# A change to a kernel

A Trainium2 kernel in Tile for eight cores. Each change is traced through the code before it is run; then its result is given, and at the end why.

## The inputs

The reference program's inputs, by name, type and shape, before any split over the cores:

~~~text
L0_attn_x: bfloat16 [8, 512, 128]
L0_ffn_gate_weight: bfloat16 [64, 128]
L0_ffn_e_bias: bfloat16 [64]
L0_ffn_w1: bfloat16 [64, 64, 128]
L0_ffn_w2: bfloat16 [64, 128, 64]
L0_ffn_w3: bfloat16 [64, 64, 128]
L0_ffn_shared_gate: bfloat16 [128, 128]
L0_ffn_shared_up: bfloat16 [128, 128]
L0_ffn_shared_down: bfloat16 [128, 128]
~~~

## The kernel

This version passes the check below.

~~~python
import ml_dtypes
import numpy as np
import concourse.bass as bass
from concourse import mybir
BF = mybir.dt.bfloat16
FP16 = mybir.dt.float16
F32 = mybir.dt.float32
ACT = mybir.ActivationFunctionType
ALU = mybir.AluOpType
AX = mybir.AxisListType
GROUPS = [list(range(8))]
def input_shard_spec():
    a = ("core_a", "core_b", "hbm")
    return {
        "L0_attn_x": (a, None, None),
        "L0_ffn_w1": (a, None, None),
        "L0_ffn_w2": (a, None, None),
        "L0_ffn_w3": (a, None, None),
    }
def kernel(tc, ins, outs):
    nc = tc.nc
    x, gate, ebias = ins["L0_attn_x"], ins["L0_ffn_gate_weight"], ins["L0_ffn_e_bias"]
    w1, w2, w3 = ins["L0_ffn_w1"], ins["L0_ffn_w2"], ins["L0_ffn_w3"]
    sg, su, sd = ins["L0_ffn_shared_gate"], ins["L0_ffn_shared_up"], ins["L0_ffn_shared_down"]
    out = outs[0]
    bf = ml_dtypes.bfloat16
    ident = np.eye(128, dtype=np.float32)
    p = np.arange(128)
    before = (p[:, None] < p[None, :]).astype(np.float32)
    cb_np = np.concatenate([before] * 3 + [before + ident] * 4, axis=1).astype(bf)
    tiny = np.broadcast_to(-(np.arange(64) + 1) * 1e-20, (128, 64)).astype(np.float32)
    hmask = (p[:, None] // 8 == np.arange(16)[None, :]).astype(np.float32)
    ca_np = np.concatenate([ident.astype(bf), hmask.view(bf), hmask.astype(bf)], axis=1)
    cf_np = np.concatenate([tiny, ident], axis=1).astype(np.float32)
    lt_np = -(np.arange(9)[None, :] < np.arange(8)[:, None]).astype(np.float32)
    lt_np[:, 8] = 128.5
    ca_d = nc.inline_tensor(ca_np, name="ca_tab")
    cb_d = nc.inline_tensor(cb_np, name="cb_tab")
    cf_d = nc.inline_tensor(cf_np, name="cf_tab")
    lt_d = nc.inline_tensor(lt_np, name="lt_tab")
    wk_d = [nc.dram_tensor(f"wk_dram{t}", [2, 32, 256], BF) for t in range(2)]
    xh_d = nc.dram_tensor("xh_dram", [16, 512, 8], BF)
    from contextlib import ExitStack
    BANK = 2048
    with ExitStack() as es:
        cp = es.enter_context(tc.sbuf_pool(name="const", bufs=1))
        wp = es.enter_context(tc.sbuf_pool(name="work", bufs=2))
        fb = es.enter_context(tc.sbuf_pool(name="fb", bufs=1))
        pp = es.enter_context(tc.psum_pool(name="pp", bufs=1))
        def ptile(shape, dt, tag, bank, bufs=1):
            return pp.tile(shape, dt, name=tag, tag=tag, offset=bank * BANK, bufs=bufs)
        def rt(shape, dt=F32):
            return ptile(shape, dt, f"rt{flip[0]}", 7 - flip[0])
        flip = [0]
        nmh = cp.tile([128, 1], F32, name="nmh")
        nc.gpsimd.memset(nmh[:], -0.5)
        euler = cp.tile([128, 1], F32, name="euler")
        nc.gpsimd.memset(euler[:], float(np.e))
        zero = cp.tile([128, 512], BF, name="zero")
        nc.vector.memset(zero[:], 0.0)
        def warm(n, width=512):
            pz = ptile([128, 512], F32, "po", 6)
            for _ in range(n):
                nc.tensor.matmul(pz[:, 0:width], zero[:, 0:128], zero[:, 0:width], start=True, stop=True)
        ones = cp.tile([128, 1], BF, name="ones")
        nc.gpsimd.memset(ones[:], 1.0)
        mean_w = cp.tile([128, 1], BF, name="mean_w")
        nc.gpsimd.memset(mean_w[:], 1.0 / 512)
        xm = cp.tile([128, 4, 16, 128], BF, name="xm")
        nc.vector.memset(xm[:, 0, 8:16], 0.0)
        nc.vector.memset(xm[:, 1], 0.0)
        nc.gpsimd.memset(xm[:, 2:4], 0.0)
        warm(5)
        ca = cp.tile([128, 176], BF, name="ca")
        nc.scalar.dma_start(out=ca[:], in_=ca_d[:, :])
        x_sb = cp.tile([128, 4, 128], BF, name="x_sb")
        nc.sync.dma_start(out=x_sb[:], in_=x[0].rearrange("(p k) d -> p k d", k=4))
        cf = cp.tile([128, 192], F32, name="cf")
        nc.sync.dma_start(out=cf[:], in_=cf_d[:, :])
        idb = ca[:, 0:128]
        hmb = ca[:, 160:176]
        hm = ca[:, 128:160].bitcast(F32)
        tiny_t, idf = cf[:, 0:64], cf[:, 64:192]
        graw = cp.tile([64, 128], BF, name="graw")
        nc.sync.dma_start(out=graw[:], in_=gate[:, :])
        w13raw = cp.tile([128, 2, 4, 128], BF, name="w13raw")
        w2raw = cp.tile([128, 8, 64], BF, name="w2raw")
        nc.sync.dma_start(out=w13raw[:, 0], in_=w1.rearrange("e f h -> (e f) h").rearrange("(q p) h -> p q h", p=128))
        nc.sync.dma_start(out=w13raw[:, 1], in_=w3.rearrange("e f h -> (e f) h").rearrange("(q p) h -> p q h", p=128))
        nc.sync.dma_start(out=w2raw[:], in_=w2.rearrange("e h f -> h e f"))
        eb_b = cp.tile([128, 64], BF, name="eb_b")
        nc.sync.dma_start(out=eb_b[:], in_=ebias[:].unsqueeze(0).broadcast_to([128, 64]))
        sraw = cp.tile([128, 3, 128], BF, name="sraw")
        nc.sync.dma_start(out=sraw[:, 0], in_=sg[:, :])
        nc.sync.dma_start(out=sraw[:, 1], in_=su[:, :])
        nc.sync.dma_start(out=sraw[:, 2], in_=sd[:, :])
        cb = cp.tile([128, 896], BF, name="cb")
        nc.sync.dma_start(out=cb[:], in_=cb_d[:, 0:896])
        ust = cb[:, 0:896]
        pid = nc.sync.partition_id()
        lt = cp.tile([64, 9], F32, name="lt")
        nc.sync.dma_start(out=lt[:], in_=lt_d[bass.ds(pid, 1), :].broadcast_to([64, 9]))
        xT = cp.tile([128, 512], BF, name="xT")
        pts2 = [ptile([128, 256], BF, "tt", 4, 2) for _ in range(2)]
        for k in range(4):
            nc.tensor.transpose(pts2[k // 2][:, (k % 2) * 128 : (k % 2 + 1) * 128], x_sb[:, k], idb)
        pmu = rt([128, 1])
        for k in range(4):
            nc.tensor.matmul(pmu[:], x_sb[:, k], mean_w[:], start=(k == 0), stop=(k == 3))
        nc.vector.tensor_copy(xT[:, 0:256], pts2[0][:])
        nc.scalar.copy(xT[:, 256:512], pts2[1][:])
        wbc = cp.tile([128, 2, 32, 256], BF, name="wbc")
        spare = wbc[:].rearrange("p t j c -> p (t j c)").rearrange("p (a b) -> p a b", b=512)
        xsq = spare[:, 31]
        nc.scalar.activation(xsq, xT[:], ACT.Square)
        def mask(eng, s, h):
            eng.tensor_scalar(xm[:, s, h], xT[:, s * 128 : (s + 1) * 128], hm[:, h : h + 1], None, ALU.mult)
        for h in list(range(8, 16)) + list(range(8)):
            s0 = 0 if h >= 8 else 1
            nc.sync.dma_start(
                out=xm[8 * h : 8 * h + 8, s0:4, h],
                in_=xT[8 * h : 8 * h + 8, s0 * 128 : 512].rearrange("p (s t) -> p s t", t=128),
            )
        for h in range(2):
            mask(nc.vector, 0, h)
        warm(2)
        musum = cp.tile([128, 1], F32, name="musum")
        muf = cp.tile([128, 16], F32, name="muf")
        mub = cp.tile([128, 2, 16], BF, name="mub")
        nc.vector.tensor_copy(musum[:], pmu[:])
        nc.vector.tensor_scalar(muf[:], hm, musum[:], None, ALU.mult)
        nc.vector.tensor_copy(mub[:, 0], muf[:])
        nc.vector.tensor_tensor(mub[:, 1], muf[:], mub[:, 0], ALU.subtract)
        mu2 = cp.tile([128, 16], BF, name="mu2")
        nc.gpsimd.tensor_tensor(mu2[:], mub[:, 0], mub[:, 0], ALU.mult)
        for h in range(2, 8):
            mask(nc.vector, 0, h)
        scr = spare[:, 24:30].bitcast(F32).rearrange("p (c a) b -> p c (a b)", a=2)
        sco, prd, slow = scr[:, 0], scr[:, 1], scr[:, 2].rearrange("p (s d) -> p s d", s=4)
        bad = cp.tile([128, 64], BF, name="bad")
        badr = cp.tile([128, 1], BF, name="badr")
        c156 = cp.tile([128, 128], BF, name="c156")
        nc.gpsimd.memset(c156[:], 156.0)
        flag = cp.tile([128, 1], mybir.dt.int32, name="flag")
        nc.gpsimd.memset(slow, 0.0)
        mone = cp.tile([128, 1], F32, name="mone")
        nc.gpsimd.memset(mone[:], -1.0)
        def range_check(pnrm):
            for k in range(4):
                nc.tensor.matmul(pnrm[:, k], xsq[:, k * 128 : (k + 1) * 128], hmb, start=True, stop=False)
                nc.tensor.matmul(pnrm[:, k], c156[:], mu2[:], start=False, stop=True)
            nc.vector.tensor_scalar(bad[:], pnrm[:].rearrange("p k h -> p (k h)"), 75.0, 0.0, ALU.is_gt, ALU.add, accum_out=badr[:])
        def range_flag():
            pf = rt([128, 1])
            nc.tensor.matmul(pf[:], c156[:], badr[:], start=True, stop=True)
            nc.vector.tensor_copy(flag[:], pf[:])
        def slow_attention():
            rv = nc.gpsimd.value_load(flag[0:1, 0:1], min_val=0, max_val=156 * 128 * 64)
            with tc.If(rv > 0):
                g = nc.gpsimd
                kb = spare[:, 0:8].rearrange("p a (b d) -> p (a b) d", d=8)
                kc = spare[:, 8:24].bitcast(F32).rearrange("p (d a) b -> p d (a b)", a=2)
                def tree(v, n, op):
                    while n > 1:
                        n //= 2
                        if op == ALU.add:
                            g.tensor_tensor(v[..., 0:n], v[..., 0:n], v[..., n : 2 * n], ALU.add)
                        else:
                            g.tensor_tensor(v[..., 0:n], v[..., 0:n], v[..., n : 2 * n], ALU.subtract)
                            g.tensor_scalar(v[..., 0:n], v[..., 0:n], 0.0, None, ALU.max)
                            g.tensor_tensor(v[..., 0:n], v[..., 0:n], v[..., n : 2 * n], ALU.add)
                g.dma_start(out=xh_d.rearrange("h (k p) d -> p k h d", p=128)[:, 0], in_=x_sb[:, 0].rearrange("p (h d) -> p h d", d=8))
                for k in range(1, 4):
                    g.dma_start(out=xh_d.rearrange("h (k p) d -> p k h d", p=128)[:, k], in_=x_sb[:, k].rearrange("p (h d) -> p h d", d=8))
                for h in range(16):
                    g.dma_start(out=kb, in_=xh_d[h : h + 1].broadcast_to([128, 512, 8]))
                    km = fb.tile([128, 8], F32, name="km")
                    g.tensor_copy(kc, kb.rearrange("p k d -> p d k"))
                    tree(kc, 512, ALU.add)
                    g.tensor_scalar(km[:], kc[:, :, 0], 1.0 / 512, None, ALU.mult)
                    g.tensor_tensor(kc, kb.rearrange("p k d -> p d k"), km[:].unsqueeze(2).broadcast_to([128, 8, 512]), ALU.subtract)
                    q = fb.tile([128, 8], F32, name="q")
                    o8 = fb.tile([128, 8], F32, name="o8")
                    for s in range(4):
                        g.tensor_tensor(q[:], x_sb[:, s, h * 8 : h * 8 + 8], km[:], ALU.subtract)
                        g.tensor_scalar(sco, kc[:, 0], q[:, 0:1], None, ALU.mult)
                        for d in range(1, 8):
                            g.tensor_scalar(prd, kc[:, d], q[:, d : d + 1], None, ALU.mult)
                            g.tensor_tensor(sco, sco, prd, ALU.add)
                        g.tensor_copy(prd, sco)
                        tree(prd, 512, ALU.max)
                        g.tensor_scalar(sco, sco, prd[:, 0:1], -87.0, ALU.subtract, ALU.max)
                        g.tensor_tensor(sco, euler[:].broadcast_to([128, 512]), sco, ALU.pow)
                        for d in range(8):
                            g.tensor_tensor(prd, sco, kb[:, :, d], ALU.mult)
                            tree(prd, 512, ALU.add)
                            g.tensor_copy(o8[:, d : d + 1], prd[:, 0:1])
                        tree(sco, 512, ALU.add)
                        g.tensor_tensor(sco[:, 0:1], sco[:, 0:1], mone[:], ALU.pow)
                        g.tensor_scalar(slow[:, s, h * 8 : h * 8 + 8], o8[:], sco[:, 0:1], None, ALU.mult)
        V = cp.tile([128, 64, 9], FP16, name="V")
        ck = cp.tile([128, 64], F32, name="ck")
        PE = {mybir.EngineType.PE}
        def prep_values():
            pkey = rt([128, 4, 16])
            for k in range(4):
                for c in range(2):
                    nc.tensor.matmul(pkey[:, k], xT[:, k * 128 : (k + 1) * 128], mub[:, c], start=(c == 0), stop=(c == 1))
            pnrm = ptile([128, 4, 16], F32, "tt", 4, 2)
            nc.scalar.activation(ck[:], pkey[:].rearrange("p k h -> p (k h)"), ACT.Exp, scale=-1.0)
            nc.vector.tensor_copy(V[:, :, 8], ck[:])
            nc.vector.tensor_tensor(
                V[:, :, 0:8],
                x_sb[:].rearrange("p k (h d) -> p (k h) d", d=8),
                ck[:].unsqueeze(2).broadcast_to([128, 64, 8]),
                ALU.mult,
            )
            range_check(pnrm)
        wmine = cp.tile([128, 3, 512], BF, name="wmine")
        wall = cp.tile([128, 8, 3, 512], BF, name="wall")
        sT = cp.tile([128, 3, 128], BF, name="sT")
        gT = cp.tile([128, 64], F32, name="gT")
        ebp = cp.tile([128, 64], F32, name="ebp")
        def prep_weights():
            for m in range(3):
                ptw = rt([128, 512], BF)
                for q in range(4):
                    src = w13raw[:, m, q] if m < 2 else w2raw[:].rearrange("p e f -> p (e f)")[:, q * 128 : (q + 1) * 128]
                    nc.tensor.transpose(ptw[:, q * 128 : (q + 1) * 128], src, idb)
                    if q == 1:
                        yield
                nc.vector.tensor_copy(wmine[:, m], ptw[:])
                yield
            pts = rt([128, 512], BF)
            for m in range(3):
                nc.tensor.transpose(pts[:, m * 128 : (m + 1) * 128], sraw[:, m], idb)
            nc.tensor.transpose(pts[:, 384:448], graw[:], idb[0:64, 0:64])
            yield
            nc.vector.tensor_copy(sT[:], pts[:, 0:384].rearrange("p (a b) -> p a b", a=3))
            nc.vector.tensor_copy(gT[:], pts[:, 384:448])
            nc.vector.tensor_scalar(ebp[:], eb_b[:], 0.5, None, ALU.add)
            yield
            with tc.collective(replica_groups=GROUPS, shared_outs=[wall[:]], sems=1) as cc:
                (recv,) = cc.sems
                cc.remote_dma_broadcast_einops(
                    wall[:].rearrange("p r m f -> p r (m f)"),
                    wmine[:].rearrange("p m f -> p (m f)"),
                    remote_sem=recv,
                    repeat="R p f -> S p R f",
                )
                yield
                cc.wait_inc(recv, 16, acquire=[wall[:]])
            yield
        x1 = cp.tile([128, 4, 128], F32, name="x1")
        x1T = cp.tile([128, 512], BF, name="x1T")
        Msel = cp.tile([128, 4, 64], BF, name="Msel")
        wTs = cp.tile([64, 512], F32, name="wTs")
        estash = cp.tile([128, 6, 16, 128], BF, name="estash")
        stash_ix = {(1, 0): 0, (2, 0): 1, (3, 0): 2, (2, 1): 3, (3, 1): 4, (3, 2): 5}
        def ln_stats(src):
            st = wp.tile([128, 6], F32, name="st")
            nc.vector.bn_stats(st[:], src)
            return ln_rest(st)
        def ln_rest(st):
            mv = wp.tile([128, 2], F32, name="mv", bufs=3)
            nc.vector.bn_aggr(mv[:], st[:])
            ve = wp.tile([128, 1], F32, name="ve")
            rs = wp.tile([128, 1], F32, name="rs", bufs=3)
            nc.gpsimd.tensor_scalar(ve[:], mv[:, 1:2], 1.0, 1e-5, ALU.mult, ALU.add)
            nc.gpsimd.tensor_tensor(rs[:], ve[:], nmh[:], ALU.pow)
            return mv, rs
        def layernorm(dst, src):
            mv, rs = ln_stats(src)
            nc.vector.tensor_scalar(dst, src, mv[:, 0:1], rs[:], ALU.subtract, ALU.mult)
        units = [(s_, h0, nh) for s_, nh in ((0, 2), (1, 2), (2, 4), (3, 8)) for h0 in range(0, 16, nh)]
        def scores(s, h0, nh):
            nk = 4 - s
            w = nh * 128
            ps = ptile([128, 1024], F32, "S", 0, 2)
            for jj in range(nk):
                for c in range(0, w, 512):
                    c1 = min(w, c + 512)
                    nc.tensor.matmul(
                        ps[:, jj * w + c : jj * w + c1],
                        xT[:, (s + jj) * 128 : (s + jj + 1) * 128],
                        xm[:, s, h0 : h0 + nh].rearrange("p h t -> p (h t)")[:, c:c1],
                        start=True,
                        stop=True,
                    )
            es_t = wp.tile([128, 1024], BF, name="es_t", bufs=5)
            nc.scalar.activation(es_t[:, 0 : nk * w], ps[:, 0 : nk * w], ACT.Exp)
            return es_t
        def keep_transposed(s, h0, nh, es_t):
            nk = 4 - s
            if nk == 1:
                return
            ptt = ptile([128, nk - 1, nh, 128], BF, "tt", 4, 2)
            for jj in range(1, nk):
                for i in range(nh):
                    nc.tensor.transpose(ptt[:, jj - 1, i], es_t[:, (jj * nh + i) * 128 : (jj * nh + i + 1) * 128], idb)
            i0 = stash_ix[(s + 1, s)]
            nc.vector.tensor_copy(estash[:, i0 : i0 + nk - 1, h0 : h0 + nh], ptt[:])
        def pv(s, h0, nh, es_t, po, i0=0, i1=None):
            for i in range(i0, i1 or nh):
                h = h0 + i
                for j in range(4):
                    lhs = (
                        es_t[:, ((j - s) * nh + i) * 128 : ((j - s) * nh + i + 1) * 128]
                        if j >= s
                        else estash[:, stash_ix[(s, j)], h]
                    )
                    nc.tensor.matmul(po[:, h], lhs, V[:, j * 16 + h], start=(j == 0), stop=(j == 3))
        def route(s, po):
            rc = wp.tile([128, 16], F32, name="rc")
            nc.vector.reciprocal(rc[:], po[:, :, 8])
            yield None
            att = wp.tile([128, 128], F32, name="att")
            nc.vector.tensor_tensor(
                att[:].rearrange("p (h d) -> p h d", d=8),
                po[:, :, 0:8],
                rc[:].unsqueeze(2).broadcast_to([128, 16, 8]),
                ALU.mult,
            )
            yield None
            nc.vector.copy_predicated(att[:], flag[:].broadcast_to([128, 128]), slow[:, s])
            yield 0
            ys = wp.tile([128, 128], F32, name="ys", bufs=3)
            nc.vector.tensor_tensor(ys[:], att[:], x_sb[:, s], ALU.add)
            yield None
            st = wp.tile([128, 6], F32, name="st")
            nc.vector.bn_stats(st[:], ys[:])
            yield None
            mv, rs = ln_rest(st)
            yield 1
            nc.vector.tensor_scalar(x1[:, s], ys[:], mv[:, 0:1], rs[:], ALU.subtract, ALU.mult)
            yield 2
            p1 = ptile([128, 128], F32, "gu2", 2) if s == 1 else rt([128, 128])
            nc.tensor.transpose(p1[:], x1[:, s], idf)
            yield 3
            x1Tf = wp.tile([128, 128], F32, name="x1Tf")
            nc.scalar.copy(x1Tf[:], p1[:])
            if s < 2:
                nc.scalar.copy(x1T[:, s * 128 : (s + 1) * 128], p1[:])
            yield 4
            pl = ptile([128, 64], F32, "gu3", 3) if s == 1 else rt([128, 64])
            nc.tensor.matmul(pl[:], x1Tf[:], gT[:], start=True, stop=True)
            th = wp.tile([128, 64], F32, name="th", bufs=4)
            nc.scalar.activation(th[:], pl[:], ACT.Tanh, scale=0.5)
            yield 5
            sc = wp.tile([128, 64], F32, name="sc", bufs=4)
            nc.gpsimd.tensor_scalar(sc[:], th[:], 0.5, 0.5, ALU.mult, ALU.add)
            sfc = wp.tile([128, 64], F32, name="sfc", bufs=3)
            nc.vector.scalar_tensor_tensor(sfc[:], th[:], 0.5, ebp[:], ALU.mult, ALU.add)
            yield None
            m8 = wp.tile([128, 8, 8], F32, name="m8")
            for gidx in range(8):
                nc.vector.max(m8[:, gidx], sfc[:, gidx * 8 : (gidx + 1) * 8])
                yield None
            gs = wp.tile([128, 8], F32, name="gs")
            nc.vector.tensor_tensor(gs[:], m8[:, :, 0], m8[:, :, 1], ALU.add)
            yield None
            gm = wp.tile([128, 8], F32, name="gm")
            nc.vector.max(gm[:], gs[:])
            yield 6
            tmp = wp.tile([128, 64], F32, name="tmp", bufs=4)
            nc.vector.scalar_tensor_tensor(
                tmp[:].rearrange("p (a b) -> p a b", b=8),
                gs[:].unsqueeze(2).broadcast_to([128, 8, 8]),
                gm[:, 3:4],
                sfc[:].rearrange("p (a b) -> p a b", b=8),
                ALU.is_ge,
                ALU.mult,
            )
            yield None
            nc.vector.tensor_tensor(tmp[:], tmp[:], tiny_t, ALU.add)
            yield None
            t8 = wp.tile([128, 8], F32, name="t8", bufs=4)
            nc.vector.max(t8[:], tmp[:])
            yield None
            nc.vector.tensor_scalar(Msel[:, s], tmp[:], t8[:, 7:8], None, ALU.is_ge)
            yield 7
            wu = wp.tile([128, 64], F32, name="wu", bufs=4)
            den = wp.tile([128, 1], F32, name="den", bufs=4)
            nc.vector.scalar_tensor_tensor(wu[:], tmp[:], t8[:, 7:8], sc[:], ALU.is_ge, ALU.mult, accum_out=den[:])
            yield None
            nc.vector.tensor_scalar(den[:], den[:], 1e-20, 0.4, ALU.add, ALU.mult)
            yield None
            nc.vector.reciprocal(den[:], den[:])
            yield None
            (nc.gpsimd if s == 0 else nc.vector).tensor_scalar(wu[:], wu[:], den[:], None, ALU.mult)
            yield 8
            pw = rt([64, 128])
            nc.tensor.transpose(pw[:], wu[:], idf)
            if s >= 2:
                nc.gpsimd.tensor_copy(x1T[:, s * 128 : (s + 1) * 128], x1Tf[:])
            yield 9
            nc.scalar.copy(wTs[:, s * 128 : (s + 1) * 128], pw[:])
            yield 10
        def run(b, stage):
            flip[0] = 1 if b == 3 else 0 if b == 2 else flip[0]
            while done[b] < stage:
                got = next(R[b])
                if got is not None:
                    done[b] = got
        def seq(order):
            for b in map(int, order.replace(" ", "")):
                flip[0] = 1 if b == 3 and done[3] < 7 else 0
                got = next(R[b])
                if got is not None:
                    done[b] = got
        done = {}
        prs = cp.tile([128, 17, 2, 512], BF, name="prs")
        def wtile(j, m):
            return sT[:, m] if j == 32 else wall[:, j // 4, m, (j % 4) * 128 : (j % 4 + 1) * 128]
        ffn_units = [(q, t) for t in range(2) for q in range(17)]
        gu = {}
        def ffn_mm(k, fill=0):
            q, t = ffn_units[k]
            tok = slice(256 * t, 256 * t + 256)
            n = 2 if q < 16 else 1
            pair = []
            for m in range(2):
                bank = 4 + k % 2 if m == 0 else k % 4 if k < 26 else (k - 26) % 3
                pm = ptile([128, 2, 256], F32, f"gu{bank}", bank)
                for _ in range(fill * m):
                    nc.tensor.matmul(pm[:].rearrange("p a b -> p (a b)"), zero[:, 0:128], zero[:], start=True, stop=True)
                for i in range(n):
                    nc.tensor.matmul(pm[:, i], wtile(2 * q + i, m), x1T[:, tok], start=True, stop=True)
                pair.append(pm)
            gu[k] = pair
        halves = {}
        def ffn_silu(k):
            n = 2 if ffn_units[k][0] < 16 else 1
            sl = wp.tile([128, 2, 256], BF, name="sl", bufs=8)
            nc.scalar.activation(sl[:, 0:n], gu[k][0][:, 0:n], ACT.Silu)
            halves[k] = sl
        def ffn_up(k, kind):
            n = 2 if ffn_units[k][0] < 16 else 1
            pu = gu.pop(k)[1]
            if kind != "D":
                ub = wp.tile([128, 2, 256], BF, name="ub", bufs=6)
                nc.scalar.copy(ub[:, 0:n], pu[:, 0:n])
                pu = ub
            halves[k] = halves[k], pu, kind
        def ffn_act(k, kind):
            ffn_silu(k)
            ffn_up(k, kind)
        def ffn_mul(k):
            q, t = ffn_units[k]
            n = 2 if q < 16 else 1
            sl, pu, kind = halves.pop(k)
            (nc.gpsimd if kind == "P" else nc.vector).tensor_tensor(
                prs[:, q, 0:n, 256 * t : 256 * t + 256], pu[:, 0:n], sl[:, 0:n], ALU.mult
            )
        call = cp.tile([64, 9, 1], F32, name="call")
        nc.gpsimd.memset(call[:, 8], 1.0)
        warm_act = cp.tile([128, 1], F32, name="warm_act")
        pws = prep_weights()
        R = {}
        plan = {
            8: [(0, 0)], 9: [(0, 1)], 10: [(0, 2)], 11: [(0, 4)], 12: [(0, 5)], 13: [(0, 6)], 14: [(0, 7)], 15: [(0, 8)],
            16: [(1, 0)], 17: [(1, 1)], 18: [(1, 2), (0, 10)],
        }
        mixed = {mybir.EngineType.PE, mybir.EngineType.Activation, mybir.EngineType.DVE, mybir.EngineType.Pool}
        with tc.manual_schedule(engines=mixed):
            ets = {0: scores(*units[0])}
            ets[1] = scores(*units[1])
            prep_values()
            po = {}
            for n in range(21):
                if n == 5:
                    slow_attention()
                if n + 2 < len(units):
                    ets[n + 2] = scores(*units[n + 2])
                if n < len(units):
                    keep_transposed(*units[n], ets[n])
                if n > 0:
                    u = units[n - 1]
                    if u[1] == 0:
                        flip[0] = u[0] % 2
                        po[u[0]] = ptile([128, 16, 9], F32, f"po{flip[0]}", 6 + flip[0])
                    pv(*u, ets.pop(n - 1), po[u[0]])
                    if n == 1:
                        range_flag()
                    for _ in range({2: 1, 3: 1, 4: 1, 5: 1, 6: 1, 7: 1, 8: 2, 9: 1, 20: 1}.get(n, 0)):
                        next(pws)
                    if units[n][0] != u[0]:
                        R[u[0]], done[u[0]] = route(u[0], po[u[0]]), -1
                for b, stage in plan.get(n, []):
                    run(b, stage)
            def mm(*ks):
                for k in ks:
                    ffn_mm(k)
            flip[0] = 1
            po[3] = ptile([128, 16, 9], F32, "po1", 7)
            R[3], done[3] = route(3, po[3]), -1
            A, M = ffn_act, ffn_mul
            def keep_warm(n, bank):
                pz = ptile([128, 512], F32, f"gu{bank}", bank)
                nc.tensor.matmul(pz[:, 0:n], zero[:, 0:128], zero[:, 0:n], start=True, stop=True)
            pv(*units[20], ets[20], po[3], 0, 3)
            keep_warm(384, 0)
            seq("1")
            pv(*units[20], ets.pop(20), po[3], 3)
            keep_warm(320, 0)
            seq("11")
            nc.scalar.activation(warm_act[:], nmh[:], ACT.Silu)
            pv(*units[21], ets.pop(21), po[3])
            seq("2222 1 2121 3131313")
            mm(0, 1)
            keep_warm(512, 2)
            A(0, "P")
            seq("2")
            seq("2")
            seq("2")
            mm(2)
            ffn_silu(1)
            seq("2")
            ffn_up(1, "P")
            seq("313 11111 3 1 2")
            mm(3)
            seq("3")
            seq("3")
            ffn_silu(2)
            seq("3")
            ffn_mm(4, 1)
            ffn_up(2, "P")
            M(0)
            M(1)
            A(3, "P")
            mm(5)
            M(2)
            A(4, "P")
            seq("21212222 22 22 3 2323323323 33")
            pc = ptile([64, 512], F32, "po", 6)
            def cumsum(s):
                nc.tensor.matmul(pc[:], Msel[:, s], ust[:, 384 - 128 * s : 896 - 128 * s], start=(s == 0), stop=(s == 3))
            cumsum(0)
            cumsum(1)
            mm(6)
            M(3)
            A(5, "P")
            A(6, "D")
            seq("31313131 33")
            pn = ptile([64, 1], F32, "rt0", 7)
            for s in range(4):
                nc.tensor.matmul(pn[:], Msel[:, s], ones[:], start=(s == 0), stop=(s == 3))
            mm(7)
            cmine = cp.tile([64, 1], F32, name="cmine")
            nc.vector.tensor_copy(cmine[:], pn[:])
            with tc.collective(replica_groups=GROUPS, shared_outs=[call[:, 0:8]], sems=1) as cc:
                (recv,) = cc.sems
                cc.remote_dma_broadcast_einops(call[:, 0:8], cmine[:], remote_sem=recv, repeat="R p f -> S p R f")
                M(4)
                mm(8)
                A(7, "D")
                M(5)
                M(6)
                seq("23232323")
                cumsum(2)
                seq("1")
                A(8, "P")
                mm(9)
                seq("1")
                M(7)
                A(9, "D")
                cumsum(3)
                seq("2")
                M(8)
                mm(10)
                seq("2")
                M(9)
                A(10, "P")
                seq("3")
                mm(11)
                seq("3")
                M(10)
                A(11, "D")
                mm(12)
                cc.wait_inc(recv, 16, acquire=[call[:, 0:8]])
            cl = cp.tile([64, 9], F32, name="cl")
            thr = cp.tile([64, 1], F32, name="thr")
            nc.vector.scalar_tensor_tensor(
                cl[:], call[:].rearrange("p r f -> p (r f)"), 1.0, lt[:], ALU.mult, ALU.mult, accum_out=thr[:]
            )
            wk = cp.tile([64, 512], BF, name="wk")
            for t in range(2):
                tok = slice(256 * t, 256 * t + 256)
                nc.vector.scalar_tensor_tensor(wk[:, tok], pc[:, tok], thr[:], wTs[:, tok], ALU.is_le, ALU.mult)
                nc.sync.dma_start(out=wk_d[t].rearrange("h j c -> j h c"), in_=wk[:, tok])
            M(11)
            for t in range(2):
                for q0, q1 in ((0, 2), (2, 5), (5, 8), (8, 12), (12, 16)):
                    nc.sync.dma_start(
                        out=wbc[:, t, 2 * q0 : 2 * q1],
                        in_=wk_d[t][:, 2 * q0 : 2 * q1].unsqueeze(1).broadcast_to([2, 64, 2 * (q1 - q0), 256]),
                    )
            fin = cp.tile([128, 4, 128], BF, name="fin")
            every = cp.tile([128, 2, 8, 2, 128], BF, name="every")
            def weigh(q, t, pool):
                tok = slice(256 * t, 256 * t + 256)
                (nc.gpsimd if pool else nc.vector).tensor_tensor(
                    prs[:, q, :, tok], prs[:, q, :, tok], wbc[:, t, 2 * q : 2 * q + 2], ALU.mult
                )
            def open_acc(blocks, bank):
                acc = ptile([128, len(blocks), 128], F32, f"pacc{bank}", bank)
                for n, b in enumerate(blocks):
                    nc.tensor.matmul(acc[:, n], idf, x1[:, b], start=(n == 0), stop=False, skip_group_check=True)
                return acc
            def ffn_out(q, t, blocks, acc, last=False):
                for i in range(2 if q < 16 else 1):
                    for n, s in enumerate(blocks):
                        lhs = prs[:, q, i, 256 * t + s * 128 : 256 * t + (s + 1) * 128]
                        nc.tensor.matmul(acc[:, n], lhs, wtile(2 * q + i, 2), start=False, stop=last, skip_group_check=True)
            def finish(acc, blocks):
                k = len(blocks)
                mv2 = wp.tile([128, 2, 2], F32, name="mv2")
                st2 = wp.tile([128, 2, 6], F32, name="st2")
                for i in range(k):
                    nc.vector.bn_stats(st2[:, i], acc[:, i])
                for i in range(k):
                    nc.vector.bn_aggr(mv2[:, i], st2[:, i])
                rs2 = wp.tile([128, 2], F32, name="rs2")
                if k == 1:
                    nc.scalar.activation(rs2[:, 0:1], mv2[:, 0, 1:2], ACT.Sqrt, bias=eps[:])
                else:
                    nc.gpsimd.tensor_scalar(rs2[:], mv2[:, :, 1], 1.0, 1e-5, ALU.mult, ALU.add)
                    nc.gpsimd.tensor_tensor(rs2[:], rs2[:], nmh[:].broadcast_to([128, 2]), ALU.pow)
                return acc, blocks, mv2, rs2
            def normalise(part):
                acc, blocks, mv2, rs2 = part
                if len(blocks) == 1:
                    nc.vector.reciprocal(rs2[:, 0:1], rs2[:, 0:1])
                for i, b in enumerate(blocks):
                    nc.vector.tensor_scalar(fin[:, b], acc[:, i], mv2[:, i, 0:1], rs2[:, i : i + 1], ALU.subtract, ALU.mult)
            def send(cc, b0, n, sem):
                cc.remote_dma_broadcast_einops(
                    every[:, b0 // 2, :, b0 % 2 : b0 % 2 + n].rearrange("p r b d -> p r (b d)"),
                    fin[:, b0 : b0 + n].rearrange("p b d -> p (b d)"),
                    remote_sem=sem,
                    repeat="R p f -> S p R f",
                )
            def store(t, eng):
                eng.dma_start(
                    out=out.rearrange("r (p k) d -> p r k d", k=4)[:, :, 2 * t : 2 * t + 2], in_=every[:, t]
                )
            eps = cp.tile([128, 1], F32, name="eps")
            nc.gpsimd.memset(eps[:], 1e-5)
            jobs = [(q, t) for t in range(2) for q in range(16)]
            accs = {}
            made = [0]
            due, ready3 = [], []
            clock = {True: 0.0, False: 0.0}
            left = {0: 16, 2: 16}
            def job(pool):
                if made[0] < 32:
                    q, t = jobs[made[0]]
                    weigh(q, t, pool)
                    clock[pool] = max(clock[pool], clock[False] - 0.4, 0.39 * made[0] + 0.6) + (1.11 if pool else 0.34)
                    made[0] += 1
                    due.append((clock[pool], q, t))
            def outs(upto, most=99, upto3=None):
                due.sort()
                while due and due[0][0] <= upto and most > 0:
                    most -= 1
                    at, q, t = due.pop(0)
                    if t == 0:
                        if 0 not in accs:
                            accs[0] = open_acc((0, 1), 7)
                            ffn_out(16, 0, (0, 1), accs[0])
                        left[0] -= 1
                        ffn_out(q, 0, (0, 1), accs[0], left[0] == 0)
                    else:
                        if 2 not in accs:
                            accs[2] = open_acc((2,), 6)
                            accs[3] = open_acc((3,), 3)
                        left[2] -= 1
                        ffn_out(q, 1, (0,), accs[2])
                        ready3.append((at, q))
                while ready3 and ready3[0][0] <= (upto if upto3 is None else upto3):
                    ffn_out(ready3.pop(0)[1], 1, (1,), accs[3])
            start = 20
            part = None
            wait = 0
            kinds = "DDPDDDDD" + "DCDCCDCCDCCDCC"
            with ExitStack() as late:
                def advance():
                    nonlocal part, wait, cc
                    if part is not None and wait == 0:
                        normalise(part)
                        cc = late.enter_context(tc.collective(replica_groups=GROUPS, shared_outs=[every[:, 0]], sems=1))
                        send(cc, 0, 2, cc.sems[0])
                        part, wait = None, -1
                    if wait > 0:
                        wait -= 1
                    if part is None and wait == 0 and left[0] == 0:
                        part, wait = finish(accs[0], (0, 1)), 2
                for k in range(12, 34):
                    u = k - start
                    if k + 1 < 34:
                        mm(k + 1)
                    A(k, kinds[k - 12])
                    M(k)
                    if u >= 0:
                        clock[False] += 0.34 if kinds[k - 12] == "C" else 0.6
                        if u % 3 != 2 or u > 7:
                            job(True)
                        job(False)
                        if u % 3 == 2:
                            job(False)
                        outs(clock[False] - 0.7, 1 if u < 6 else 2)
                    advance()
                nc.scalar.activation(warm_act[:], eps[:], ACT.Sqrt)
                ffn_started = False
                while made[0] < 32:
                    if made[0] % 4 == 0 and made[0] < 27:
                        job(True)
                    job(False)
                    outs(clock[False] - 0.7)
                    advance()
                    if 2 in accs and not ffn_started:
                        ffn_started = True
                        ffn_out(16, 1, (0,), accs[2])
                        ffn_out(16, 1, (1,), accs[3])
                while wait >= 0:
                    outs(1e9, 2, clock[False] - 1)
                    advance()
                outs(1e9, 99, clock[False] - 1)
                outs(1e9)
                cc.wait_inc(cc.sems[0], 16, acquire=[every[:, 0]])
            with tc.collective(replica_groups=GROUPS, shared_outs=[every[:, 1]], sems=1) as cc:
                p2 = finish(accs[2], (2,))
                p3 = finish(accs[3], (3,))
                normalise(p2)
                send(cc, 2, 1, cc.sems[0])
                normalise(p3)
                send(cc, 3, 1, cc.sems[0])
                nc.scalar.copy(warm_act[:], fin[:, 3, 0:1])
                store(0, nc.scalar)
                cc.wait_inc(cc.sems[0], 32, acquire=[every[:, 1]])
            store(1, nc.sync)
~~~

## The check

Each version is built for the chip and then run in the instruction-level simulator with its race detector on. The run must end, and the outputs must be finite and agree with the reference within bounds. A version can fail by a data race, a semaphore race, a deadlock, NaN or inf, wrong values, a read of memory that it has not written, or a refusal by the build. The simulator fills memory that was never written with NaN and refuses most reads of bytes that still belong to an earlier tile. Tile gives a tile its slot at its first write; tiles of one tag take their slots in the order in which the code first writes them, while other ready work may be reordered; a deadlock over slots is found when the kernel is built. The race detector takes semaphore waits and drains, with what follows from them, as order. Queue order serves between TensorE's matmuls and transposes, except in the row-tile case below; on another engine it does not order a compute instruction's write after an earlier compute instruction's read, whatever the distance. It also counts as data races, when nothing orders them, two engines on one PSUM bank and 32-partition quadrant, reads included; two matmuls from different row tiles of one tiling mode into one bank and quadrant; and two Pool instructions in which different Q7 cores both read or both write the same 16 partitions, the cores being counted from each operand's start partition. A wait on an engine's compute instruction covers its earlier compute instructions. Most reads of SBUF or PSUM bytes last written under another tensor's name are refused, padding included.

## Change 1, to the kernel above

~~~diff
--- before.py
+++ after.py
@@ -334,15 +334,19 @@
             yield 1
             nc.vector.tensor_scalar(x1[:, s], ys[:], mv[:, 0:1], rs[:], ALU.subtract, ALU.mult)
             yield 2
-            p1 = ptile([128, 128], F32, "gu2", 2) if s == 1 else rt([128, 128])
+            p1 = ptile([128, 128], F32, "tt", 4, 2) if s == 1 else rt([128, 128])
             nc.tensor.transpose(p1[:], x1[:, s], idf)
             yield 3
             x1Tf = wp.tile([128, 128], F32, name="x1Tf")
-            nc.scalar.copy(x1Tf[:], p1[:])
-            if s < 2:
-                nc.scalar.copy(x1T[:, s * 128 : (s + 1) * 128], p1[:])
+            if s == 1:
+                nc.vector.tensor_copy(x1T[:, 128:256], p1[:])
+                nc.vector.tensor_copy(x1Tf[:], p1[:])
+            else:
+                nc.scalar.copy(x1Tf[:], p1[:])
+            if s == 0:
+                nc.scalar.copy(x1T[:, 0:128], p1[:])
             yield 4
-            pl = ptile([128, 64], F32, "gu3", 3) if s == 1 else rt([128, 64])
+            pl = ptile([128, 64], F32, "tt", 4, 2) if s == 1 else rt([128, 64])
             nc.tensor.matmul(pl[:], x1Tf[:], gT[:], start=True, stop=True)
             th = wp.tile([128, 64], F32, name="th", bufs=4)
             nc.scalar.activation(th[:], pl[:], ACT.Tanh, scale=0.5)
@@ -396,12 +400,6 @@
             yield 9
             nc.scalar.copy(wTs[:, s * 128 : (s + 1) * 128], pw[:])
             yield 10
-        def run(b, stage):
-            flip[0] = 1 if b == 3 else 0 if b == 2 else flip[0]
-            while done[b] < stage:
-                got = next(R[b])
-                if got is not None:
-                    done[b] = got
         def seq(order):
             for b in map(int, order.replace(" ", "")):
                 flip[0] = 1 if b == 3 and done[3] < 7 else 0
@@ -431,14 +429,14 @@
         halves = {}
         def ffn_silu(k):
             n = 2 if ffn_units[k][0] < 16 else 1
-            sl = wp.tile([128, 2, 256], BF, name="sl", bufs=8)
+            sl = wp.tile([128, 2, 256], BF, name="sl", bufs=10)
             nc.scalar.activation(sl[:, 0:n], gu[k][0][:, 0:n], ACT.Silu)
             halves[k] = sl
         def ffn_up(k, kind):
             n = 2 if ffn_units[k][0] < 16 else 1
             pu = gu.pop(k)[1]
             if kind != "D":
-                ub = wp.tile([128, 2, 256], BF, name="ub", bufs=6)
+                ub = wp.tile([128, 2, 256], BF, name="ub", bufs=8)
                 nc.scalar.copy(ub[:, 0:n], pu[:, 0:n])
                 pu = ub
             halves[k] = halves[k], pu, kind
@@ -458,8 +456,8 @@
         pws = prep_weights()
         R = {}
         plan = {
-            8: [(0, 0)], 9: [(0, 1)], 10: [(0, 2)], 11: [(0, 4)], 12: [(0, 5)], 13: [(0, 6)], 14: [(0, 7)], 15: [(0, 8)],
-            16: [(1, 0)], 17: [(1, 1)], 18: [(1, 2), (0, 10)],
+            8: "000", 9: "000", 11: "0", 12: "00", 13: "0", 14: "00000", 15: "00000", 16: "101010", 17: "10101",
+            18: "10000", 19: "1100",
         }
         mixed = {mybir.EngineType.PE, mybir.EngineType.Activation, mybir.EngineType.DVE, mybir.EngineType.Pool}
         with tc.manual_schedule(engines=mixed):
@@ -486,8 +484,7 @@
                         next(pws)
                     if units[n][0] != u[0]:
                         R[u[0]], done[u[0]] = route(u[0], po[u[0]]), -1
-                for b, stage in plan.get(n, []):
-                    run(b, stage)
+                seq(plan.get(n, ""))
             def mm(*ks):
                 for k in ks:
                     ffn_mm(k)
@@ -495,88 +492,84 @@
             po[3] = ptile([128, 16, 9], F32, "po1", 7)
             R[3], done[3] = route(3, po[3]), -1
             A, M = ffn_act, ffn_mul
-            def keep_warm(n, bank):
-                pz = ptile([128, 512], F32, f"gu{bank}", bank)
-                nc.tensor.matmul(pz[:, 0:n], zero[:, 0:128], zero[:, 0:n], start=True, stop=True)
-            pv(*units[20], ets[20], po[3], 0, 3)
-            keep_warm(384, 0)
+            nc.scalar.activation(warm_act[:], nmh[:], ACT.Silu)
+            pv(*units[20], ets.pop(20), po[3])
             seq("1")
-            pv(*units[20], ets.pop(20), po[3], 3)
-            keep_warm(320, 0)
-            seq("11")
-            nc.scalar.activation(warm_act[:], nmh[:], ACT.Silu)
+            mm(0)
             pv(*units[21], ets.pop(21), po[3])
             seq("2222 1 2121 3131313")
-            mm(0, 1)
-            keep_warm(512, 2)
+            mm(1)
             A(0, "P")
+            M(0)
+            mm(2)
+            A(1, "P")
             seq("2")
+            mm(3)
             seq("2")
+            ffn_silu(2)
             seq("2")
-            mm(2)
-            ffn_silu(1)
+            ffn_up(2, "P")
             seq("2")
-            ffn_up(1, "P")
             seq("313 11111 3 1 2")
-            mm(3)
+            M(1)
+            mm(4)
+            ffn_silu(3)
             seq("3")
             seq("3")
-            ffn_silu(2)
+            ffn_up(3, "P")
             seq("3")
-            ffn_mm(4, 1)
-            ffn_up(2, "P")
-            M(0)
-            M(1)
-            A(3, "P")
             mm(5)
             M(2)
             A(4, "P")
+            mm(6)
+            M(3)
+            A(5, "P")
             seq("21212222 22 22 3 2323323323 33")
             pc = ptile([64, 512], F32, "po", 6)
             def cumsum(s):
                 nc.tensor.matmul(pc[:], Msel[:, s], ust[:, 384 - 128 * s : 896 - 128 * s], start=(s == 0), stop=(s == 3))
             cumsum(0)
             cumsum(1)
-            mm(6)
-            M(3)
-            A(5, "P")
-            A(6, "D")
+            mm(7)
+            A(6, "C")
+            mm(8)
+            cumsum(2)
+            A(7, "C")
+            M(4)
+            mm(9)
             seq("31313131 33")
             pn = ptile([64, 1], F32, "rt0", 7)
             for s in range(4):
                 nc.tensor.matmul(pn[:], Msel[:, s], ones[:], start=(s == 0), stop=(s == 3))
-            mm(7)
             cmine = cp.tile([64, 1], F32, name="cmine")
             nc.vector.tensor_copy(cmine[:], pn[:])
             with tc.collective(replica_groups=GROUPS, shared_outs=[call[:, 0:8]], sems=1) as cc:
                 (recv,) = cc.sems
                 cc.remote_dma_broadcast_einops(call[:, 0:8], cmine[:], remote_sem=recv, repeat="R p f -> S p R f")
-                M(4)
-                mm(8)
-                A(7, "D")
                 M(5)
+                A(8, "C")
                 M(6)
+                mm(10)
+                M(7)
+                seq("1")
+                A(9, "P")
+                seq("1")
                 seq("23232323")
-                cumsum(2)
-                seq("1")
-                A(8, "P")
-                mm(9)
-                seq("1")
-                M(7)
-                A(9, "D")
                 cumsum(3)
-                seq("2")
                 M(8)
-                mm(10)
+                mm(11)
+                A(10, "D")
                 seq("2")
                 M(9)
-                A(10, "P")
+                mm(12)
+                seq("2")
+                A(11, "D")
+                M(10)
                 seq("3")
-                mm(11)
+                mm(13)
                 seq("3")
-                M(10)
-                A(11, "D")
-                mm(12)
+                A(12, "D")
+                M(11)
                 cc.wait_inc(recv, 16, acquire=[call[:, 0:8]])
             cl = cp.tile([64, 9], F32, name="cl")
             thr = cp.tile([64, 1], F32, name="thr")
@@ -588,7 +581,7 @@
                 tok = slice(256 * t, 256 * t + 256)
                 nc.vector.scalar_tensor_tensor(wk[:, tok], pc[:, tok], thr[:], wTs[:, tok], ALU.is_le, ALU.mult)
                 nc.sync.dma_start(out=wk_d[t].rearrange("h j c -> j h c"), in_=wk[:, tok])
-            M(11)
+            M(12)
             for t in range(2):
                 for q0, q1 in ((0, 2), (2, 5), (5, 8), (8, 12), (12, 16)):
                     nc.sync.dma_start(
@@ -682,7 +675,7 @@
             start = 20
             part = None
             wait = 0
-            kinds = "DDPDDDDD" + "DCDCCDCCDCCDCC"
+            kinds = "DPDDDDD" + "DCDCCDCCDCCDCC"
             with ExitStack() as late:
                 def advance():
                     nonlocal part, wait, cc
@@ -695,14 +688,14 @@
                         wait -= 1
                     if part is None and wait == 0 and left[0] == 0:
                         part, wait = finish(accs[0], (0, 1)), 2
-                for k in range(12, 34):
+                for k in range(13, 34):
                     u = k - start
                     if k + 1 < 34:
                         mm(k + 1)
-                    A(k, kinds[k - 12])
+                    A(k, kinds[k - 13])
                     M(k)
                     if u >= 0:
-                        clock[False] += 0.34 if kinds[k - 12] == "C" else 0.6
+                        clock[False] += 0.34 if kinds[k - 13] == "C" else 0.6
                         if u % 3 != 2 or u > 7:
                             job(True)
                         job(False)
~~~

### Trace

1. Hunks in order.
 - `route`: for s == 1, `p1` and `pl` move from tags gu2/gu3 (banks 2, 3) to tag tt (bank 4, two slots). The copies of `p1` for s == 1 move to VectorE. s == 0 keeps ScalarE and still takes `rt(...)`.
 - `run` is removed. It was the code that set `flip[0]` only for b of 2 and 3 and kept it otherwise.
 - `sl` goes from 8 to 10 buffers and `ub` from 6 to 8, each buffer 1024 bytes per partition.
 - `plan` becomes strings, driven by `seq(plan.get(n, ""))`.
 - The tail: `keep_warm` is removed, the FFN units are re-ordered, `mm(0)` comes before the pv of unit 21, `cumsum(2)` is earlier, and the main loop starts at 13.

2. Route yields, counted by `next` calls. 1 is rc, 2 att, 3 copy_predicated, 4 ys, 5 bn_stats, 6 ln_rest, 7 x1, 8 the `p1` transpose, 9 its copies, 10 `pl` and tanh, 11 sc/sfc, 12 to 19 the eight maxes, 20 gs, 21 gm, 22 to 24 tmp, tmp, t8, 25 Msel, 26 to 29 wu, den, reciprocal, wu, 30 pw, 31 wTs. A 32nd call would raise StopIteration.

3. Do the strings stay within 31?
 - R[0]: n=8 gives 3, n=9 gives 6, n=11 gives 7, n=12 gives 9, n=13 gives 10, n=14 gives 15, n=15 gives 20, n=16 gives 23, n=17 gives 25, n=18 gives 29, n=19 gives 31. It ends exactly.
 - R[1]: n=16 gives 3, n=17 gives 6, n=18 gives 7, n=19 gives 9, then `seq("1")` gives 10. The later strings add 3+3, 7, 2, 4, 1 and 1, reaching 31.
 - R[0] is created at n=8 and R[1] at n=16, before `seq` is called there. No generator is over-run.

4. The s == 1 tiles on tag tt. The `p1` transpose is call 8, at n=19, after `keep_transposed` of unit 19, the last user of that tag in the unit loop (unit 20 has nk == 1 and returns). `pl` is call 10, in `seq("1")` before `mm(0)`. The tag's two slots start at bank 4, and its largest tile is 3·2·128·2 = 1536 bytes, so the slots are banks 4 and 5. `mm(0)` then writes gu4 in bank 4 after both in PE order, and the readers (VectorE copies, ScalarE tanh) depend on nothing behind `mm(0)`. VectorE reading fp32 PSUM and writing SBUF is legal. `x1T[:, 128:256]` is written before `mm(0)` reads columns 0 to 255. This move closes.

5. What replaces the flip handling of `run`? The bank of each `rt` tile comes from
 `return ptile(shape, dt, f"rt{flip[0]}", 7 - flip[0])`,
 so flip 0 means rt0 in bank 7 and flip 1 means rt1 in bank 6. The accumulators are placed by
 `po[u[0]] = ptile([128, 16, 9], F32, f"po{flip[0]}", 6 + flip[0])`
 with `flip[0] = u[0] % 2`: block 0 in bank 6, block 1 in bank 7, block 2 in bank 6. While block b accumulates, the same flip sends `rt` tiles to the other bank.

6. Before the change, `run` for b == 0 executed `flip[0] = 1 if b == 3 else 0 if b == 2 else flip[0]`, which left the value 1 set at n=9. So block 0's `p1`, `pl` and later tiles were rt1 in bank 6, free once `att` of block 0 had read `po0`. `seq` has a different line:
 `flip[0] = 1 if b == 3 and done[3] < 7 else 0`.
 For b == 0 it sets flip to 0, always. Does block 0 therefore take bank 7 while block 1 accumulates there?

7. By hand.
 - n=8: u is unit 7 of block 0, flip is 0, and "000" makes calls 1 to 3. No PSUM tile is requested.
 - n=9: u is unit 8 = (1, 0, 2), so flip becomes 1 and `po[1]` is po1 in bank 7. `pv` of unit 8 writes heads 0 and 1. `next(pws)` runs with flip 1. Then `seq("000")` sets flip to 0.
 - n=10: u[1] is not 0, so flip stays 0. pv of unit 9.
 - n=11: pv of unit 10, then call 7.
 - n=12: pv of unit 11, then "00" makes calls 8 and 9. Call 8 for s == 0 takes `rt([128, 128])` with flip 0: tag rt0, bank 7, and `nc.tensor.transpose(p1[:], x1[:, s], idf)` is its first write.
 - n=13 to 16: pv of units 12 to 15 write heads 8 to 15 of the same `po[1]`, in bank 7.
 - n=16: R[1] begins, and `rc` and `att` read `po[1]`, its last uses.

8. Could the two tiles share the bank without overlap? `po1` is 16·9·4 = 576 bytes from the start of bank 7, and `p1` is 512 bytes from the same start. They overlap in bytes. They could not both be live.

9. How is it resolved? The new `p1` can take bank 7 only when `po1` is released, and the release depends on every accessor of `po1`: the pv matmuls of units 8 to 15 and block 1's reads of `rc` and `att`. The whole unit loop sits inside `with tc.manual_schedule(engines=mixed)`, with PE among the engines, so PE keeps program order: the `p1` transpose at n=12 stands ahead of the pv of units 12 to 15. The transpose waits for the release, and the release waits for matmuls behind the transpose. That is a cycle over slots, present on every schedule. The Trainium skill's PSUM page says that matmuls start and complete in program order, so the later pv cannot go ahead of the blocked transpose on the chip either.

10. Could s == 0 have been diverted? The new conditional reads `ptile(..., "tt", 4, 2) if s == 1 else rt([128, 128])`, so block 0 is not diverted. `pl` at n=13 (call 10) asks for rt0 again, with the same obstacle. Block 0's call 30 (`pw`) falls at n=19, after `att` of block 1 (n=16), and would be free.

11. Was the same call pattern safe in the old tail? There `seq("1")` with flip 0 came while `po[3]` held po1 in bank 7, but block 1 took gu2 and gu3 for `p1` and `pl`, avoiding bank 7. Block 2's call 8 comes after block 3's calls 1 and 2 in "3131313". So `seq`'s flip of 0 was written for the tail, and does not suit n=9 to 16.

12. Remaining places.
 - `sl` and `ub` grow by 4096 bytes per partition together; the growth is small.
 - `kinds` has 7 + 14 = 21 entries for k from 13 to 33, indexed by `k - 13`; the counts agree.
 - `M(12)` follows `A(12, "D")`, and `mm(13)` precedes `A(13, ...)`.
 - `cumsum(2)` needs `Msel[:, 2]`, block 2's call 25. Block 2's calls before it are 4+1+2 = 7, then four single calls to 11, one to 12, and in the long string "21212222 22 22 3 2323323323 33" 6+2+2+4 = 14 to 26. It is written in time.

13. Weighing. The single certain fault is bank 7: block 0's `p1` at n=12 needs the bytes of `po[1]`, which is still being accumulated by matmuls that PE must issue later. It follows from the order of the code and is met when the slots are assigned, before any value is computed. If the overlap were let through unordered, the later read of `po[1]` would meet another tile's bytes, but release-based slots make it a wait that cannot end. The forecast is a deadlock found at the build.

Verdict before the run: it deadlocks (chance of passing: 3 in 100).

### Result

The version deadlocked.

~~~text
concourse.bass_interp.DeadlockException: Deadlock detected!
Tile rt0_10140 (needed by I-10141, InstMatmult from kernel.py::338) is waiting for a slot of tag 'rt0' (without tag= or offset=, a tile's tag is its name) of pool 'pp' (bufs=1); live tiles on the bytes of that tag's free slots: po1_10056.
If tiles on the same bytes must be live at the same time, give one of them other bytes, for example with offset= or a larger ring window.
Core 0, ins I-10143, InstTensorCopy from kernel.py::345 deadlocked waiting for instruction I-10141, InstMatmult from kernel.py::338 to complete in instruction I-10143
Core 0, ins I-10144, InstTensorCopy from kernel.py::347 deadlocked waiting for instruction I-10143, InstTensorCopy from kernel.py::345 to start in instruction I-10144
Core 0, ins I-10146, InstMatmult from kernel.py::283 deadlocked waiting for instruction I-10141, InstMatmult from kernel.py::338 to start in instruction I-10146
Core 0, ins I-10147, InstMatmult from kernel.py::283 deadlocked waiting for instruction I-10146, InstMatmult from kernel.py::283 to start in instruction I-10147
Core 0, ins I-10148, InstMatmult from kernel.py::283 deadlocked waiting for instruction I-10147, InstMatmult from kernel.py::283 to start in instruction I-10148
Core 0, ins I-10150, InstActivation from kernel.py::291 deadlocked waiting for instruction I-10147, InstMatmult from kernel.py::283 to complete in instruction I-10150
Core 0, ins I-10150, InstActivation from kernel.py::291 deadlocked waiting for instruction I-10146, InstMatmult from kernel.py::283 to complete in instruction I-10150
Core 0, ins I-10150, InstActivation from kernel.py::291 deadlocked wait
~~~

## Trying a fix

Steps 6, 7 and 9 found this fault: rt0_10140, first written by I-10141 at line 338, needs bank 7 while po1_10056 is live there. `seq` must keep the unit loop's flip, 1 from n=9 to 16, so that block 0's `p1` and `pl` take bank 6.

~~~diff
--- before.py
+++ after.py
@@ -403,5 +403,6 @@
         def seq(order):
             for b in map(int, order.replace(" ", "")):
-                flip[0] = 1 if b == 3 and done[3] < 7 else 0
+                if 3 in done:
+                    flip[0] = 1 if b == 3 and done[3] < 7 else 0
                 got = next(R[b])
                 if got is not None:
~~~

`done[3]` first exists after the unit loop, so the loop keeps its own flip and the tail is unchanged. Block 0's two tiles follow `att` of block 0 in bank 6 and end before `po[2]` opens at n=17; `pw` at n=19 takes bank 7 after `po[1]`. The tail's banks, recounted, are each released before reuse, and SBUF comes to about 205,000 of about 212,800 bytes per partition. A second fault hidden in the re-ordered tail is the remaining risk. Chance of passing: 88 in 100.

The patched version passed the check.

The run confirms that the bank 7 cycle is gone and no second fault hid behind it; it was not run on a chip. The patch cures the fault for the check and keeps all that change 1 set out to do. "`seq` must keep the unit loop's flip" says too much: giving block 0's `p1` and `pl` tag rt1 in bank 6 outright would serve too. The SBUF total itself is not printed.

## Why change 1 failed

A tile's first write waits for the last uses of the earlier tile on its bytes. With PE among the engines of `tc.manual_schedule`, PE keeps program order, so a first write on PE can never start if one of those uses stands behind it on PE, as the pv matmuls of units 12 to 15 do here, or depends on an instruction that does. The offsets in `rt` and `po` give the shared bytes, and the message gives the live tile. Before change 1, `run` left `flip[0]` alone for b == 0, so `p1` and `pl` of block 0 were rt1 tiles, written after `att` had read block 0's accumulator.

On a chip. The build stops while the instructions are being ordered, so no program exists and nothing reaches a chip.

The trace in hindsight. The forecast was right. Steps 5, 6, 7 and 9 decided it, step 6 as far as `p1` and `pl` go. Step 12 says block 2 makes "4+1+2 = 7" calls, "then four single calls to 11"; "2222 1 2121 3131313" holds six 2s, so it makes 6, then 10, then 11 after "313 11111 3 1 2". The long string holds 14 2s, as step 12 says, so it ends at 25, not 26. Call 25 is Msel, so `cumsum(2)` is just in time and the conclusion stands. Step 10 calls `pw` "free"; the patched version agrees, since the loop's flip is 0 from n=17 and `pw` takes bank 7 at n=19. Step 6 is wrong in "and later tiles": block 0's only later `rt` tile is `pw`, which the passing kernel took at n=18, after n=17 had set `flip[0]` to 0 for block 2, so it was rt0 in bank 7.

To carry over. When a change swaps one driver of a generator for another, compare the shared state each sets before the step, here `flip[0]`, and work out which bank every later tile lands in while an accumulator is still open.
